# A change to a kernel

A Trainium2 kernel in raw Bass. Each change is traced through the code before it is run; then its result is given, and at the end why.

## The inputs

From the reference program:

~~~python
kernel_name = 'mk_xattn_ffn_d2_seqx_r4_f8dcd1'
~~~

The reference program's inputs, by name, type and shape:

~~~text
x: float32 [64, 128, 256]
ctx_1024: float32 [64, 128, 256]
L0_xattn_Wq: float32 [256, 1024]
L0_xattn_Wkv: float32 [256, 2048]
L0_xattn_Wo: float32 [1024, 256]
L0_xattn_ln1_w: float32 [256]
L0_xattn_ln1_b: float32 [256]
L0_xattn_ln2_w: float32 [256]
L0_xattn_ln2_b: float32 [256]
L0_ffn_router_w: float32 [16, 256]
L0_ffn_correction_bias: float32 [16]
L0_ffn_gate_w: float32 [16, 256, 64]
L0_ffn_up_w: float32 [16, 256, 64]
L0_ffn_down_w: float32 [16, 64, 256]
L0_ffn_shared_gate_w: float32 [512, 256]
L0_ffn_shared_up_w: float32 [512, 256]
L0_ffn_shared_down_w: float32 [256, 512]
L1_ffn_w1: float32 [1024, 256]
L1_ffn_conv_w: float32 [1024, 1, 3]
L1_ffn_conv_b: float32 [1024]
L1_ffn_w2: float32 [256, 1024]
~~~

## The kernel

This version passes the check below. Parts that the changes do not touch are left out, as marked.

~~~python
from contextlib import ExitStack
import numpy as np
from concourse import mybir
F32 = mybir.dt.float32
F32R = mybir.dt.float32r
BF16 = mybir.dt.bfloat16
F16 = mybir.dt.float16
ALU = mybir.AluOpType
ACT = mybir.ActivationFunctionType
AX = mybir.AxisListType
P = 128
SEQS, TOK, DIM = 64, 128, 256
# ... lines 13 to 15 left out
EXPERTS, HID, SHARED = 16, 64, 512
# ... lines 17 to 23 left out
NG = SEQS // GB
class Stage:
# ... lines 26 to 31 left out
    def sems(self, *names):
        return [self.sem(n) for n in names]
    def sb(self, n, shape, dt=F32):
        return self.ctx.enter_context(self.nc.sbuf_tensor(f"{self.name}_{n}", shape, dt))
# ... lines 36 to 38 left out
    def banks(self, n, count):
        return self.ctx.enter_context(self.nc.psum_tensor(f"{self.name}_{n}", [P, count, 512], F32))
    def __exit__(self, kind, *rest):
        return self.ctx.__exit__(kind, *rest)
class Steps:
    def __init__(self, nc, name):
        self.sem, self.count = nc.alloc_semaphore(name), 0
# ... lines 46 to 49 left out
def attention(nc, dve_step, pool_step, x_all, ident, half, ctx_norm, x, ctx, wq, wkv, wo, ln_cols):
# ... lines 51 to 65 left out
    with Stage(nc, "attention") as st:
# ... lines 67 to 93 left out
        ctx_loaded, cols_loaded = st.sems("ctx_loaded", "cols_loaded")
        const_made, w_high, w_split = st.sems("const_made", "weights_high", "weights_split")
        stats_made, rstd_made, normed = st.sems("stats_made", "rstd_made", "normed")
        turned_in, kv_scaled, kv_high, kv_split = st.sems("turned_in", "kv_scaled", "kv_high", "kv_split")
        q_made, q_high, q_split = st.sems("q_made", "q_high", "q_split")
        k_made, k_high, k_split = st.sems("k_made", "k_high", "k_split")
        v_made, v_copied = st.sems("v_made", "v_copied")
        scored, maxed, exped = st.sems("scored", "maxed", "exponentials_made")
        inverted, divided = st.sems("sums_inverted", "divided")
        p_turned, p_copied = st.sems("probs_turned", "probs_copied")
        weighed, att_high, att_split = st.sems("values_weighed", "att_high", "att_split")
        out_made, x_added = st.sems("out_made", "x_added")
# ... lines 106 to 191 left out
        def pe_program(pe):
# ... lines 193 to 252 left out
            def score(n):
# ... lines 254 to 257 left out
                banks = [take_bank("s", 2 * n + e) for e in range(2)]
# ... lines 259 to 332 left out
        def act_program(act):
            def split_inputs(b):
# ... lines 335 to 341 left out
                for k in range(KD):
# ... lines 343 to 349 left out
                    act.activation(kv_hi[p % 2][:, k, :, e, :], kv_full[k][:, :, :], ACT.Copy).then_inc(kv_high, 1)
# ... lines 351 to 357 left out
            def high_k(c):
# ... lines 359 to 361 left out
                act.activation(k_hi[c % 2][:, :, :].rearrange("p e t -> p (e t)"), bank_of("k", c)[:, :],
                               ACT.Copy, scale=1.0).then_inc(k_high, 1)
# ... lines 364 to 370 left out
            def exponentials(n):
# ... lines 372 to 374 left out
                for h in range(QH):
                    m, e = divmod(h, 2)
                    made = act.activation(prob[n % 2][:, h, :],
                                          bank_of("s", 2 * n + e)[:, m * 256:(m + 1) * 256], ACT.Exp,
                                          bias=neg_max[:, n % 2, 2 * e + m:2 * e + m + 1],
# ... lines 380 to 389 left out
            def high_weight(n):
                act.wait_ge(stage_loaded[n % STAGES], 16 * (n // STAGES + 1))
                act.activation(staged[n][1], stage_of(n), ACT.Copy).then_inc(w_high, 1)
# ... lines 393 to 558 left out
        def pool_program(pool):
            pool.memset(half[:, :], -0.5)
            pool_step(pool, pool.memset(ident[:, :], 0.0))
            pool.affine_select(out=ident[:, :], in_=ident[:, :], compare_op=ALU.not_equal, fill=1.0, base=0,
                               pattern=[[-1, P]], channel_multiplier=1).then_inc(const_made, 1)
# ... lines 564 to 600 left out
def experts(nc, dve_step, pool_step, x_all, ident, half, router, bias, gate, up, down, s_gate, s_up, s_down, shares,
# ... lines 602 to 606 left out
    with Stage(nc, "experts") as st:
# ... lines 608 to 611 left out
        bias_w = st.sb("bias", [P, EXPERTS])
# ... lines 613 to 658 left out
        below_made, w_high, w_split = st.sems("below_made", "weights_high", "weights_split")
        stats_made, rstd_made = st.sems("stats_made", "rstd_made")
        normed, turned, xT_copied, xT_high, xT_split = st.sems("normed", "turned", "xT_copied", "xT_high", "xT_split")
        logits_made, tanh_made, routed = st.sems("logits_made", "tanh_made", "routed")
        comb_turned, comb_ready, shares_stored = st.sems("combine_turned", "combine_ready", "shares_stored")
        spread_loaded = [st.sem(f"spread_loaded{m}") for m in range(RING)]
        gate_made, silu_made, up_made = st.sems("gate_made", "silu_made", "up_made")
        silu_weighed, hid_weighed, hid_high, hid_split = st.sems("silu_weighed", "hidden_weighed", "hidden_high",
                                                                 "hidden_split")
        down_made, out_added = st.sems("down_made", "out_added")
        far_measured, far_rstd_made, far_normed, far_turned, far_copied = st.sems(
            "far_measured", "far_rstd_made", "far_normed", "far_turned", "far_copied")
        norms_stored, norms_loaded, far_summed = st.sems("norms_stored", "norms_loaded", "far_summed")
        multiplied, clamped, far_stored, ctx_loaded = st.sems("multiplied", "clamped", "far_stored", "ctx_loaded")
        order = list(range(TILES, TILES + STILES)) + list(range(TILES))
        per = TILES + STILES
        N = NG * per
# ... lines 676 to 704 left out
        def sp_program(sp):
            sp.dma_start(router_w[:, :, :], router.rearrange("(k p) n -> p k n", p=P)).then_inc(small_loaded, 16)
            sp.dma_start(bias_w[:, :], bias).then_inc(small_loaded, 16)
# ... lines 708 to 744 left out
        def pe_program(pe):
# ... lines 746 to 768 left out
            def three_pass(ps, parts, w, r):
                n = 0
                for k in range(KD):
                    for l, x_ in ((parts[0], xT_hi[r]), (parts[0], xT_lo[r]), (parts[1], xT_hi[r])):
                        made = pe.matmul(ps, l[:, k, w], x_[:, k, :], start=n == 0, stop=n == 3 * KD - 1)
# ... lines 774 to 796 left out
            def down_proj(n):
# ... lines 798 to 806 left out
                for i in range(GB):
                    for j, (l, r) in enumerate(((hid_hi, 0), (hid_hi, 1), (hid_lo, 0))):
                        made = pe.matmul(out_ps[i // 2][:, (i % 2) * DIM:(i % 2 + 1) * DIM],
                                         l[n % 3][:, i * TOK:(i + 1) * TOK], down_w[r][:, m, :],
                                         start=t == 0 and i % 2 == 0 and j == 0, stop=t == per - 1 and j == 2,
                                         skip_group_check=True)
                made.then_inc(down_made, 1)
            def turn_far(g, k):
# ... lines 815 to 819 left out
                for i in range(GB):
                    made = pe.transpose(far_ps[:, i * P:(i + 1) * P], xn[:, i, k * P:(k + 1) * P], ident[:, :])
# ... lines 822 to 834 left out
            for n in range(N + 2):
                g, t = divmod(n, per)
                for k in range(KD):
                    if far_in(n, 7 + k) is not None:
                        turn_far(far_in(n, 7 + k), k)
                if far_in(n, 10) is not None:
                    multiply(far_in(n, 10))
                if n < N:
# ... lines 843 to 845 left out
                if n < N and t == 1:
# ... lines 847 to 855 left out
        def act_program(act):
            def high_weight(n):
                src, buf, hi, lo = staged[n]
                act.wait_ge(stage_loaded[n % STAGES], 16 * (n // STAGES + 1))
                act.activation(hi, buf, ACT.Copy).then_inc(w_high, 1)
            def copy_x(g, k):
# ... lines 862 to 867 left out
                act.copy(xT[:, k, :], misc[:, :]).then_inc(xT_copied, 1)
            def high_x(g):
# ... lines 870 to 873 left out
                act.activation(xT_hi[s][:, :, :], xT[:, :, :], ACT.Copy).then_inc(xT_high, 1)
# ... lines 875 to 880 left out
            def copy_weights(g):
# ... lines 882 to 886 left out
                act.copy(combT[:, :], misc[0:EXPERTS, :]).then_inc(comb_ready, 1)
# ... lines 888 to 893 left out
            def high_hidden(n):
# ... lines 895 to 897 left out
                act.activation(hid_hi[n % 3][:, :], weighed[n % 2], ACT.Copy).then_inc(hid_high, 1)
# ... lines 899 to 909 left out
            for n in range(N):
# ... lines 911 to 925 left out
                if far_in(n, 11) is not None:
                    clamp(far_in(n, 11))
            clamp(NG - 1)
        def dve_program(dve):
            tt, ts = dve.tensor_tensor, dve.tensor_scalar
            def step(made):
                dve_step(dve, made)
# ... lines 933 to 936 left out
            def measure(g):
                for i in range(GB):
                    made = dve.bn_stats(raw[:, i, :], x_all[:, GB * g + i, :])
                dve_step(dve, made)
# ... lines 941 to 943 left out
            def norm(g):
# ... lines 945 to 949 left out
                for i in range(GB):
                    made = ts(xn[:, i, :], x_all[:, GB * g + i, :], mv[:, i, 0:1], rstd[:, i:i + 1],
                              ALU.subtract, ALU.mult)
# ... lines 953 to 960 left out
            def rank_of(n, ge, gt, out):
                for i in range(GB):
                    made = tt(ge[:, i], ge[:, i], below[:, 0:n, 0:n], ALU.mult)
                step(made)
                step(tt(ge, ge, gt, ALU.max))
                step(dve.tensor_reduce(out, ge, AX.X, ALU.add))
# ... lines 967 to 971 left out
            def route_groups(g):
# ... lines 973 to 976 left out
                step(ts(sc[:, :, :], tmp[:, :, :], 0.5, 0.5, ALU.mult, ALU.add))
                step(tt(sb_[:, :, :], sc[:, :, :], bias_w[:, :].unsqueeze(1).broadcast_to([P, GB, EXPERTS]), ALU.add))
# ... lines 979 to 985 left out
                step(tt(gs[:, :, :].rearrange("p b g -> p (b g)"), tops[:, 0, :], tops[:, 3, :], ALU.add))
            def route_mask(g):
                compare(gs[:, :, :], GROUPS, gcmp[:, 0], gcmp[:, 1])
                rank_of(GROUPS, gcmp[:, 0], gcmp[:, 1], gmask[:, :, :])
                step(ts(gmask[:, :, :], gmask[:, :, :], PICK_GROUPS - 0.5, None, ALU.is_lt))
                step(ts(gneg[:, :, :], gmask[:, :, :], 1.0, BIG, ALU.subtract, ALU.mult))
                step(tt(flat(masked), flat(sb_), g4(gmask), ALU.mult))
                step(tt(flat(masked), flat(masked), g4(gneg), ALU.add))
# ... lines 994 to 997 left out
            def route_weights(g):
                step(ts(rank[:, :, :], rank[:, :, :], PICK - 0.5, None, ALU.is_lt))
                if g:
                    dve.wait_ge(comb_turned, g)
                step(tt(comb[:, :, :], sc[:, :, :], rank[:, :, :], ALU.mult))
                step(dve.tensor_reduce(wsum[:, 0, :], comb[:, :, :], AX.X, ALU.add))
                step(ts(wsum[:, 0, :], wsum[:, 0, :], 1e-20, None, ALU.add))
                step(dve.reciprocal(wsum[:, 1, :], wsum[:, 0, :]))
                tt(comb[:, :, :], comb[:, :, :], wsum[:, 1, :].unsqueeze(2).broadcast_to([P, GB, EXPERTS]), ALU.mult
                   ).then_inc(routed, 1)
            route = (route_groups, route_mask, route_compare, route_rank, route_weights)
            def weigh_hidden(n):
                s = n % 2
                dve.wait_ge(silu_made, n + 1)
                if is_routed(n):
                    turns, m = divmod(spreads(n), RING)
                    dve.wait_ge(spread_loaded[m], 32 * (turns + 1))
                    tt(silu[s][:, :], silu[s][:, :], spread[:, m, :], ALU.mult).then_inc(silu_weighed, 1)
# ... lines 1016 to 1019 left out
                tt(weighed[s], silu[s][:, :], u_ps[s][:, :], ALU.mult).then_inc(hid_weighed, 1)
            def add_out(g):
                dve.wait_ge(down_made, per * (g + 1))
                for i in range(2):
                    xs = x_all[:, GB * g + 2 * i:GB * g + 2 * i + 2, :].rearrange("p b d -> p (b d)")
                    made = tt(xs, xs, out_ps[i][:, :], ALU.add)
                made.then_inc(out_added, 1)
            def measure_far(g):
# ... lines 1028 to 1030 left out
                dve_step(dve, made)
# ... lines 1032 to 1034 left out
            def norm_far(g):
# ... lines 1036 to 1039 left out
                dve_step(dve, dve.scalar_tensor_tensor(far_norm[:, 0, :], far_mv[:, :, 1], float(DIM), far_rstd[:, :],
                                                       ALU.mult, ALU.mult))
                tt(far_norm[:, 1, :], far_norm[:, 0, :], far_rstd[:, :], ALU.mult)
                for i in range(GB):
                    made = ts(xn[:, i, :], x_all[:, GB * g + i, :], far_mv[:, i, 0:1], far_rstd[:, i:i + 1],
                              ALU.subtract, ALU.mult)
                made.then_inc(far_normed, 1)
            def copy_far(g, k):
# ... lines 1048 to 1053 left out
                ts(xT[:, k, :], far_ps[:, :], -2.0, None, ALU.mult).then_inc(far_copied, 1)
            def add_norms(g):
# ... lines 1056 to 1060 left out
                for i in range(GB):
                    cols = slice(i * TOK, (i + 1) * TOK)
                    made = dve.scalar_tensor_tensor(far[:, i, :], far_ps[:, cols],
                                                    ctx_norm[:, GB * g + i:GB * g + i + 1], norm_row[:, i, :],
                                                    ALU.add, ALU.add)
# ... lines 1066 to 1074 left out
            for n in range(N + 2):
                g, t = divmod(n, per)
                if far_in(n, 6) is not None:
                    norm_far(far_in(n, 6))
                for k in range(KD):
                    if far_in(n, 7 + k) is not None:
                        copy_far(far_in(n, 7 + k), k)
                if far_in(n, 11) is not None:
                    add_norms(far_in(n, 11))
                if n < N:
# ... lines 1085 to 1097 left out
                if far_in(n, 3) is not None:
# ... lines 1099 to 1104 left out
        def pool_program(pool):
            pool_step(pool, pool.memset(below[:, :, :], 1.0))
            pool.affine_select(out=below[:, :, :], in_=below[:, :, :], compare_op=ALU.is_gt, fill=0.0, base=0,
                               pattern=[[1, EXPERTS], [-1, EXPERTS]], channel_multiplier=0).then_inc(below_made, 1)
            def inverse_std(g):
                pool.wait_ge(stats_made, g + 1)
                pool_step(pool, pool.tensor_scalar(var_eps[:, :], mv[:, :, 1], EPS, None, ALU.add))
# ... lines 1112 to 1121 left out
            def inverse_std_far(g):
                pool.wait_ge(far_measured, g + 1)
                pool_step(pool, pool.tensor_scalar(far_var_eps[:, :], far_mv[:, :, 1], EPS, None, ALU.add))
# ... lines 1125 to 1127 left out
            for n in range(N):
# ... lines 1129 to 1134 left out
                if far_in(n, 3) is not None:
# ... lines 1136 to 1143 left out
class ConvWeights:
    def __init__(self, nc, st, w1T, w2T, conv_w, conv_b, ctx):
# ... lines 1146 to 1154 left out
        self.loaded, self.consts_set, self.summed, self.total, self.mean_made, self.inverted, self.ternary = st.sems(
            "loaded", "consts_set", "summed", "total", "mean_made", "inverted", "ternary")
        self.act_step = Steps(nc, "weights_act_step")
    def scratch(self, st):
# ... lines 1159 to 1163 left out
        self.two = st.sb("w_two", [P, 1])
        self.ps = st.bank("w_total")
# ... lines 1166 to 1173 left out
        for i in range(2):
            sp.dma_start(self.ctx_sb[i][:, :, :], self.ctx[GB * i:GB * i + GB].rearrange("b t d -> t b d")
                         ).then_inc(self.loaded, 16)
    def set_consts(self, pool):
        pool.memset(self.below[:, :], 1.0 - ROUND)
        pool.memset(self.two[:, :], 2.0)
        pool.memset(self.ones[:, :], 1.0).then_inc(self.consts_set, 1)
    def add_up(self, pe):
        pe.wait_ge(self.consts_set, 1)
        pe.wait_ge(self.summed, 1)
        pe.matmul(self.ps[:, 0:2], self.ones[:, :], self.sums[:, :], start=True, stop=True).then_inc(self.total, 1)
    def means(self, dve):
        dve.wait_ge(self.total, 1)
        dve.tensor_scalar(self.mean[:, :], self.ps[:, 0:2], 1.0 / (DIM * CONV_HID), 1e-5, ALU.mult, ALU.max
                          ).then_inc(self.mean_made, 1)
        dve.wait_ge(self.mean_made, 1)
        dve.reciprocal(self.inv[:, :], self.mean[:, :]).then_inc(self.inverted, 1)
    def sum_up(self, act, n):
        if not n:
            act.wait_ge(self.loaded, 96)
        made = act.activation(self.junk[:, :], self.raw[:, n, :], ACT.Abs, accum_out=self.sums[:, n:n + 1])
        if n:
            made.then_inc(self.summed, 1)
        else:
            self.act_step(act, made)
    def make_ternary(self, act, n, step):
        dst = (self.w1q[:, :, :].rearrange("p k n -> p (k n)"), self.w2q[:, :, :].rearrange("p m n -> p (m n)"))[n]
        w = self.raw[:, n, :]
        if step == 0:
            act.wait_ge(self.inverted, 1)
            act.wait_ge(self.consts_set, 1)
            self.act_step(act, act.activation(w, w, ACT.Copy, scale=self.inv[:, n:n + 1], bias=ROUND))
        if step == 1:
            self.act_step(act, act.activation(w, w, ACT.Relu, bias=self.below[:, 0:1]))
        if step == 2:
            self.act_step(act, act.activation(w, w, ACT.Relu, scale=-1.0, bias=self.two[:, 0:1]))
        if step == 3:
            act.activation(dst, w, ACT.Copy, scale=-1.0, bias=1.0).then_inc(self.ternary, 1)
def align(nc, dve_step, pool_step, dist, entries, weights, ident):
    N, LAG, CH = TOK, 2, 16
    W = N // 2
    SLOTS = N + LAG + 1
    CHUNKS = N // CH
    RING = 2 * CH
    HC = CH // 4
    PIECE = 8
    LOADS = ((0, 8), (8, 32), (32, 64), (64, 128))
    lanes = [slice(0, SEQS), slice(SEQS, 2 * SEQS)]
# ... lines 1222 to 1246 stand in the diff
            for c, (a, b) in enumerate(LOADS):
                for h in range(2):
                    sp.dma_start(cost[lanes[h], 1 + h * LAG + a:1 + h * LAG + b, 1:], dist[:, a:b, h * W:(h + 1) * W]
                                 ).then_inc(loaded[c], 16)
# ... lines 1251 to 1279 stand in the diff
                if c == 2:
                    weights.add_up(pe)
        def act_program(act):
            def hand_over(t):
                act.wait_ge(row_made, t + 1)
                act.copy(best[lanes[1], place(t + LAG), 0:1], cost[lanes[0], t + 1, W:W + 1]).then_inc(handed, 1)
            def root(p):
                for c, (a, b) in enumerate(LOADS):
                    if PIECE * p == a:
                        act.wait_ge(loaded[c], 32)
                a = 1 + PIECE * p
                b = min(a + PIECE, SLOTS)
                if not p:
                    act.activation(cost[lanes[0], a:b, 1:], cost[lanes[0], a:b, 1:], ACT.Sqrt)
                    made = act.activation(cost[lanes[1], a + LAG:b, 1:], cost[lanes[1], a + LAG:b, 1:], ACT.Sqrt)
                elif PIECE * p < N:
                    made = act.activation(cost[:, a:b, 1:], cost[:, a:b, 1:], ACT.Sqrt)
# ... lines 1297 to 1311 stand in the diff
                hand_over(t)
                if t % PIECE == 3:
                    root(t // PIECE + 1)
                c, r = divmod(t - CH - 1, CH)
                if c < 0:
                    continue
                if r == 0 or r == 10:
                    n = 2 * c + r // 10
                    if n in (4, 5):
# ... lines 1321 to 1342 stand in the diff
            pool.memset(best[:, place(0):place(0) + LAG, :], BIG)
            pool.memset(cost[lanes[0], 1:1 + N, 0:1], 0.0)
            pool_step(pool, pool.memset(cost[lanes[0], 1 + N:1 + N + LAG, :], BIG))
            pool.memset(best[lanes[0], place(0), 1:2], 0.0)
            pool.memset(cost[lanes[1], 1 + LAG:1 + LAG + N, 0:1], 0.0)
            pool.memset(cost[lanes[1], 1:1 + LAG, :], BIG).then_inc(edges_set, 1)
            pool.wait_ge(edges_set, 1)
            weights.set_consts(pool)
# ... lines 1351 to 1382 stand in the diff
                half = lanes[0] if t < LAG else lanes[1] if t >= N else slice(0, P)
                at = place(t)
                if t:
                    dve.wait_ge(row_made, t)
                    dve_step(dve, dve.tensor_tensor(best[half, at, 1:], cost[half, t, 1:], cost[half, t, 0:W], ALU.min))
                if t >= LAG:
                    dve.wait_ge(handed, t - LAG + 1)
                dve.tensor_tensor_scan(cost[half, t + 1, :], best[half, at, :], cost[half, t + 1, :], BIG, ALU.min,
                                       ALU.add).then_inc(row_made, 1)
                if t % CH == LAG - 1 and t >= CH:
                    dve.wait_ge(row_made, t + 1)
                    compare(t // CH - 1)
                if t % CH == LAG + 9 and t >= CH:
                    trace(t // CH - 1)
                if t == 63:
                    weights.means(dve)
            trace(CHUNKS - 1)
            for i in reversed(range(N)):
                h, k = i % 2, i // 2
                if i == N - 1 or i == N - 1 - CH // 2:
                    dve.wait_ge(risen, 2 * CHUNKS - (i == N - 1))
                dve_step(dve, dve.scalar_tensor_tensor(junk[lanes[h], 1:], columns[lanes[h], 1:],
                                                       path[lanes[h], i + 1:i + 2], rise[lanes[h], k, 1:], ALU.is_le,
                                                       ALU.mult, accum_out=path[lanes[1 - h], i:i + 1]))
            dve.tensor_copy(entries[0:SEQS, 1::2], path[lanes[0], 1::2])
            dve_step(dve, dve.tensor_copy(entries[0:SEQS, 0::2], path[lanes[1], 0::2]))
        with nc.Block() as block:
            block.sync(sp_program)
            block.tensor(pe_program)
            block.scalar(act_program)
            block.vector(dve_program)
            block.gpsimd(pool_program)
def conv_ffn(nc, dve_step, pool_step, x_all, ident, half, ctx, entries, weights, out):
    TILES = CONV_HID // P
    NT = NG * TILES
    w1q, w2q, w_mean, ones, cw, cb, ctx_sb = (weights.w1q, weights.w2q, weights.mean, weights.ones, weights.cw,
                                              weights.cb, weights.ctx_sb)
    with Stage(nc, "conv") as st:
        column = st.sb("column", [P, TOK])
        bounds = st.sb("path_bounds", [P, 2, SEQS])
        off_middle = st.sb("off_middle", [P, SEQS])
        neg_reach = st.sb("neg_reach", [P, SEQS])
        gap = [st.sb(f"gap{i}", [P, GB, TOK]) for i in range(2)]
        path_sb = [st.sb(f"path{i}", [P, GB, TOK]) for i in range(2)]
        raw = st.sb("raw_stats", [P, GB, 6])
        mv = st.sb("mean_var", [P, GB, 2])
        var_eps = st.sb("var_eps", [P, GB])
        rstd = st.sb("rstd", [P, GB])
# ... lines 1431 to 1455 left out
        ramp_made, bounds_made, bounds_copied = st.sems("ramp_made", "bounds_made", "bounds_copied")
        middles_made, distance_made, gap_made, path_made, expanded, x_added = st.sems(
            "middles_made", "distance_made", "gap_made", "path_made", "expanded", "x_added")
        stats_made, rstd_made = st.sems("stats_made", "rstd_made")
        normed, units_made, scaled_up, quantised = st.sems("normed", "x_units_made", "x_scaled_up", "x_quantised")
        x_turned, turned_high, x_ready = st.sems("x_turned", "turned_high", "x_ready")
        h_made, mid_made, side_made, conv_done, side_added, silu_done = st.sems(
            "hidden_made", "middle_made", "side_made", "conv_done", "side_added", "silu_done")
        h_turned, h_maxed, q2_made, q2_turned = st.sems("hidden_turned", "hidden_maxed", "q2_made", "q2_turned")
        h_scaled = st.sem("h_scaled")
        pool_rounded, act_rounded, dve_rounded = st.sems("pool_rounded", "act_rounded", "dve_rounded")
        out_made, out_weighed, finished, last_finished = st.sems("out_made", "out_weighed", "finished", "last_finished")
# ... lines 1468 to 1483 left out
        def sp_program(sp):
# ... lines 1485 to 1500 left out
            for half_ in range(2):
                rows = slice(2 * half_, 2 * half_ + 2)
                sp.wait_ge(last_finished, half_ + 1)
                sp.dma_start(out[GB * LAST + 2 * half_:GB * LAST + 2 * half_ + 2].rearrange("b t d -> t b d"),
                             x_out[LAST % 2][:, rows, :]).then_inc(stored[LAST % 2], 16)
            for s in range(2):
                sp.wait_ge(stored[s], 16 * (NG // 2) + (16 if s == LAST % 2 else 0))
        def pe_program(pe):
            def turn_entries():
                for n in range(2):
                    made = pe.transpose(ex_ps[:, n * SEQS:(n + 1) * SEQS], entries[:, 1 - n:1 - n + TOK],
                                        ident[0:SEQS, 0:SEQS])
# ... lines 1513 to 1531 left out
            def turn(g, k):
# ... lines 1533 to 1537 left out
                for i in range(GB):
                    made = pe.transpose(turn_bank(g, k)[:, i * P:(i + 1) * P], xn[g % 2][:, i, k * P:(k + 1) * P], ident[:, :])
                made.then_inc(x_turned, 1)
            def hidden(n):
                g, m = divmod(n, TILES)
                s = g % 2
                ps = h_ps[n % 3]
# ... lines 1545 to 1550 left out
                for k in range(KD):
                    for part in (xT_hi, xT_lo):
                        made = pe.matmul(ps[:, :], w1q[:, k, m * P:(m + 1) * P], part[s][:, k, :],
                                         start=k == 0 and part is xT_hi, stop=k == KD - 1 and part is xT_lo)
                made.then_inc(h_made, 1)
            def turn_hidden(n):
# ... lines 1557 to 1560 left out
                for i in range(GB):
                    made = pe.transpose(hT_ps[:, i * P:(i + 1) * P], act_h[g % 2][:, m, i * TOK:(i + 1) * TOK],
                                        ident[:, :])
                made.then_inc(h_turned, 1)
            def spread_scale(g):
# ... lines 1566 to 1568 left out
                for i in range(GB):
                    made = pe.transpose(b_ps[:, i * TOK:(i + 1) * TOK], q2[:, i:i + 1].broadcast_to([P, P]),
                                        ident[:, :])
# ... lines 1572 to 1618 left out
        def act_program(act):
            def copy_bounds():
                act.wait_ge(bounds_made, 1)
                act.copy(bounds[:, :, :], ex_ps[:, 0:2 * SEQS].rearrange("p (a b) -> p a b", a=2)
                         ).then_inc(bounds_copied, 1)
            def path_distance(g, rows=range(GB)):
# ... lines 1625 to 1627 left out
                for i in rows:
                    made = act.activation(gap[s][:, i, :], column[:, :], ACT.Abs,
                                          bias=off_middle[:, GB * g + i:GB * g + i + 1])
                made.then_inc(distance_made, 1)
            def path_gap(g, rows=range(GB), step=None):
                s = g % 2
                act.wait_ge(distance_made, g + 2 if step is None else step)
                for i in rows:
                    made = act.activation(gap[s][:, i, :], gap[s][:, i, :], ACT.Relu,
                                          bias=neg_reach[:, GB * g + i:GB * g + i + 1])
                made.then_inc(gap_made, 1)
            def path_entry(g, rows=slice(0, GB), step=None):
                s = g % 2
                act.wait_ge(gap_made, g + 2 if step is None else step)
                if g >= 2:
                    act.wait_ge(expanded, 2 * (g - 1))
                act.activation(path_sb[s][:, rows, :], gap[s][:, rows, :], ACT.Relu, scale=-4.0, bias=ones[:, 0:1]
                               ).then_inc(path_made, 1)
            def normalise(g):
# ... lines 1647 to 1650 left out
                for i in range(GB):
                    made = act.activation(x[:, i, :], x_all[:, GB * g + i, :], ACT.Identity, scale=rstd[:, i:i + 1],
                                          bias=shift[:, i:i + 1])
                made.then_inc(normed, 1)
            def scale_up(g):
                x = xn[g % 2]
                act.wait_ge(units_made, g + 1)
                for i in range(GB):
                    made = act.activation(x[:, i, :], x[:, i, :], ACT.Copy, scale=q1[:, i:i + 1], bias=ROUND)
                made.then_inc(scaled_up, 1)
            def leading_part(g, k):
# ... lines 1662 to 1665 left out
                act.activation(xT_hi[s][:, k, :], turn_bank(g, k)[:, :], ACT.Copy).then_inc(turned_high, 1)
            def taps(n):
# ... lines 1668 to 1672 left out
                act.activation(acc[n % 4][:, :, :], h, ACT.Identity, scale=cw[:, m, 1:2], bias=cb[:, m:m + 1]
# ... lines 1674 to 1676 left out
                act.activation(side[n % 2][:, :, :], h, ACT.Copy, scale=cw[:, m, 2:3]).then_inc(side_made, 1)
# ... lines 1678 to 1685 left out
            def weigh_out(g, half_):
# ... lines 1687 to 1690 left out
                for i in range(2):
                    b = 2 * half_ + i
                    made = act.activation(x_out[s][:, b, :], o_ps[:, i * DIM:(i + 1) * DIM], ACT.Copy,
                                          scale=inv2[s][:, b:b + 1])
                made.then_inc(out_weighed, 1)
            def round_tile(n):
# ... lines 1697 to 1699 left out
                weights.act_step(act, act.activation(t, t, ACT.Copy, bias=ROUND))
                if g >= 2:
                    act.wait_ge(out_made, 2 * (g - 1))
                act.activation(hq[g % 2][:, m, :], t, ACT.Copy, bias=-ROUND).then_inc(act_rounded, 1)
# ... lines 1704 to 1747 left out
        def dve_program(dve):
            def middles():
                dve.wait_ge(bounds_copied, 1)
                dve_step(dve, dve.tensor_tensor(off_middle[:, :], bounds[:, 0, :], bounds[:, 1, :], ALU.add))
                dve.tensor_tensor(neg_reach[:, :], bounds[:, 1, :], bounds[:, 0, :], ALU.subtract)
                dve_step(dve, dve.tensor_scalar(off_middle[:, :], off_middle[:, :], -0.5, None, ALU.mult))
                dve.tensor_scalar(neg_reach[:, :], neg_reach[:, :], 0.5, None, ALU.mult).then_inc(middles_made, 1)
            def add_expanded(g, half_):
# ... lines 1756 to 1758 left out
                dve.tensor_tensor(xs, xs, expand_bank(g, half_)[:, :], ALU.add).then_inc(x_added, 1)
# ... lines 1760 to 1762 left out
                dve_step(dve, made)
# ... lines 1764 to 1769 left out
            def first_normalise():
                dve.wait_ge(rstd_made, 1)
                for i in range(GB):
                    made = dve.tensor_scalar(xn[0][:, i, :], x_all[:, i, :], mv[:, i, 0:1], rstd[:, i:i + 1],
                                             ALU.subtract, ALU.mult)
                made.then_inc(normed, 1)
            def first_scale_up():
                for i in range(GB):
                    made = dve.tensor_scalar(xn[0][:, i, :], xn[0][:, i, :], q1[:, i:i + 1], ROUND, ALU.mult, ALU.add)
                made.then_inc(scaled_up, 1)
            def find_scale(g):
                dve.wait_ge(normed, g + 1)
                dve_step(dve, dve.tensor_reduce(amax[:, :], xn[g % 2][:, :, :], AX.X, ALU.max,
                                                apply_absolute_value=True))
                dve_step(dve, dve.tensor_scalar(inv1[:, :], amax[:, :], 1e-5, 1.0 / 127.0, ALU.max, ALU.mult))
                dve.tensor_scalar(x_unit[:, :], inv1[:, :], w_mean[:, 0:1], None, ALU.mult)
                dve.reciprocal(q1[:, :], inv1[:, :]).then_inc(units_made, 1)
                dve.wait_ge(units_made, g + 1)
            def whole_units(g):
                x = xn[g % 2]
                dve.wait_ge(scaled_up, g + 1)
                for i in range(GB):
                    made = dve.tensor_scalar(x[:, i, :], x[:, i, :], ROUND, x_unit[:, i:i + 1], ALU.subtract, ALU.mult)
# ... lines 1793 to 1798 left out
            def tap(n):
# ... lines 1800 to 1803 left out
                dve.scalar_tensor_tensor(a[:, :, 1:], h[:, :, 0:TOK - 1], cw[:, n % TILES, 0:1], a[:, :, 1:],
                                         ALU.mult, ALU.add).then_inc(conv_done, 1)
# ... lines 1806 to 1809 left out
            def hidden_scale(g):
                s = g % 2
                dve.wait_ge(h_maxed, TILES * (g + 1))
                dve_step(dve, dve.tensor_reduce(amax2[:, :], hmax[:, :, :], AX.X, ALU.max))
                dve_step(dve, dve.tensor_scalar(amax2[:, :], amax2[:, :], 1e-5, 1.0 / 127.0, ALU.max, ALU.mult))
# ... lines 1815 to 1819 left out
                dve_step(dve, dve.tensor_scalar(inv2[s][:, :], amax2[:, :], w_mean[:, 1:2], None, ALU.mult))
            def scale_tile(n):
# ... lines 1822 to 1824 left out
                dve.tensor_tensor(t, t, b_ps[:, :], ALU.mult).then_inc(h_scaled, 1)
            def round_tile(n):
# ... lines 1827 to 1829 left out
                dve.tensor_scalar(hq[g % 2][:, m, :], act_h[g % 2][:, m, :], ROUND, ROUND, ALU.add, ALU.subtract
# ... lines 1831 to 1885 left out
        def pool_program(pool):
            pool.iota(column[:, :], pattern=[[1, TOK]], base=0, channel_multiplier=0,
                      allow_small_or_imprecise_dtypes=True).then_inc(ramp_made, 1)
            def inverse_std(g):
# ... lines 1890 to 1895 left out
                pool.tensor_tensor(shift[:, :], neg_mean[:, :], rstd[:, :], ALU.mult).then_inc(rstd_made, 1)
# ... lines 1897 to 1909 left out
            def finish(g, half_):
                s = g % 2
                rows = slice(2 * half_, 2 * half_ + 2)
# ... lines 1913 to 1936 left out
def build(nc, x, ctx, ctxT, wq, wkv, wo, ln_cols, router, bias, gate, up, down, s_gate, s_up, s_down,
# ... lines 1938 to 1941 left out
    dve_step, pool_step = Steps(nc, "dve_step"), Steps(nc, "pool_step")
    with nc.sbuf_tensor("x_all", [P, SEQS, DIM], F32) as x_all, \
            nc.sbuf_tensor("ident", [P, P], F32) as ident, nc.sbuf_tensor("minus_half", [P, 4], F32) as half, \
            nc.sbuf_tensor("ctx_norm", [P, SEQS], F32) as ctx_norm:
# ... lines 1946 to 1948 left out
        with nc.sbuf_tensor("path_entries", [SEQS, TOK + 1], F32) as entries, Stage(nc, "weights") as st:
# ... lines 1950 to 1987 left out
~~~

## The check

Each version is built for the chip and then run in the instruction-level simulator with its race detector on. The run must end, and the outputs must be finite and agree with the reference within bounds. A version can fail by a data race, a semaphore race, a deadlock, NaN or inf, wrong values, a read of memory that it has not written, or a refusal by the build. The simulator fills memory that was never written with NaN and refuses most reads of bytes that still belong to an earlier tile. The race detector takes semaphore waits and drains, with what follows from them, as order. Queue order serves between TensorE's matmuls and transposes, except in the row-tile case below; on another engine it does not order a compute instruction's write after an earlier compute instruction's read, whatever the distance. It also counts as data races, when nothing orders them, two engines on one PSUM bank and 32-partition quadrant, reads included; two matmuls from different row tiles of one tiling mode into one bank and quadrant; and two Pool instructions in which different Q7 cores both read or both write the same 16 partitions, the cores being counted from each operand's start partition. A wait on an engine's compute instruction covers its earlier compute instructions. Most reads of SBUF or PSUM bytes last written under another tensor's name are refused, padding included.

## Change 1, to the kernel above

~~~diff
--- before.py
+++ after.py
@@ -1222,25 +1222,26 @@
     with Stage(nc, "align") as st:
         cost = st.sb("cost", [P, SLOTS, W + 1])
         best = st.sb("best", [P, RING, W + 1])
-        falls = st.sb("falls", [P, CH + LAG, W], BF16)
+        falls = st.sb("falls", [P, SLOTS, W], BF16)
         left = st.sb("left", [P, SLOTS, W], BF16)
-        moved = st.sb("moved", [P, SLOTS, W], BF16)
-        left_rows = st.sb("left_rows", [P, 2, HC * N], BF16)
-        back = st.sb("back", [P, 2 * HC, N], BF16)
+        places = st.sb("places", [P, HC, N], BF16)
+        goes_on = st.sb("goes_on", [P, 2, HC, N], BF16)
+        entered = st.sb("entered", [P, 2 * HC, N], BF16)
         rise = st.sb("rise", [P, N // 2, N], F16)
         columns = st.sb("columns", [P, N])
         junk = st.sb("products", [P, N])
         path = st.sb("path", [P, N + 1])
         plus = st.sb("ident_16", [P, P], BF16)
         minus = st.sb("minus_ident_16", [P, P], BF16)
+        minus_half = st.sb("minus_half_ident", [P, P], BF16)
+        minus_far = st.sb("minus_far_ident", [P, P], BF16)
         weights.scratch(st)
-        left_ps = st.banks("left_ps", 2)
-        moved_ps = st.banks("moved_ps", 2)
+        entry_ps = st.banks("entry_ps", 2)
         rise_ps = st.banks("rise_ps", 2)
         loaded = [st.sem(f"dist_loaded{c}") for c in range(len(LOADS))]
         edges_set, rooted, row_made, handed = st.sems("edges_set", "rooted", "row_made", "handed_over")
-        compared, gathered, copied, scanned, differed, risen = st.sems(
-            "compared", "gathered", "left_copied", "scanned", "differed", "risen")
+        consts_made, places_made, compared, gathered, scanned, differed, risen = st.sems(
+            "consts_made", "places_made", "compared", "gathered", "scanned", "differed", "risen")
         def place(t):
             return (t - LAG) % RING
         def sp_program(sp):
@@ -1251,29 +1252,33 @@
             weights.load(sp)
         def pe_program(pe):
             def gather(c):
-                pe.wait_ge(compared, c + 2)
+                pe.wait_ge(compared, c + 1)
                 if c:
                     pe.wait_ge(scanned, c)
-                for ps, flags in ((left_ps, left), (moved_ps, moved)):
-                    for h in range(2):
-                        for s in range(2):
-                            for b in range(2):
+                for b in range(2):
+                    pe.matmul(entry_ps[:, b, :], plus[:, :], places[:, :, :].rearrange("p r j -> p (r j)"),
+                              start=True, stop=False, skip_group_check=True)
+                    for weight, flags in ((minus_far, left), (minus_half, falls)):
+                        for h in range(2):
+                            for s in range(2):
                                 a = c * CH + 2 * HC * b + h + 1 + s * LAG
                                 made = pe.matmul(
-                                    ps[lanes[h], b, :].rearrange("p (r j) -> p r j", r=HC)[:, :, s * W:(s + 1) * W],
-                                    plus[:, s * SEQS:(s + 1) * SEQS], flags[:, a:a + 2 * HC - 1:2, :],
-                                    start=True, stop=True)
-                    made.then_inc(gathered, 1)
+                                    entry_ps[lanes[h], b, :].rearrange("p (r j) -> p r j", r=HC)[
+                                        :, :, s * W:(s + 1) * W],
+                                    weight[:, s * SEQS:(s + 1) * SEQS], flags[:, a:a + 2 * HC - 1:2, :],
+                                    start=False, stop=flags is falls, skip_group_check=True)
+                made.then_inc(gathered, 1)
             def differ(c):
                 pe.wait_ge(scanned, c + 1)
                 if c:
                     pe.wait_ge(risen, 2 * c)
                 for b in reversed(range(2)):
                     ps = rise_ps[:, b, 0:HC * (N - 1)].rearrange("p (r j) -> p r j", r=HC)
-                    pe.matmul(ps, plus[:, :], back[:, b * HC:(b + 1) * HC, 0:N - 1], start=True, stop=False)
-                    pe.matmul(ps, minus[:, :], back[:, b * HC:(b + 1) * HC, 1:], start=False, stop=True
+                    pe.matmul(ps, plus[:, :], entered[:, b * HC:(b + 1) * HC, 1:], start=True, stop=False)
+                    pe.matmul(ps, minus[:, :], entered[:, b * HC:(b + 1) * HC, 0:N - 1], start=False, stop=True
                               ).then_inc(differed, 1)
-            pe.wait_ge(compared, 1)
+            pe.wait_ge(consts_made, 1)
+            pe.wait_ge(places_made, 1)
             for c in range(CHUNKS):
                 gather(c)
                 differ(c)
@@ -1297,15 +1302,10 @@
                 else:
                     made = act.activation(cost[lanes[1], a:b, 1:], cost[lanes[1], a:b, 1:], ACT.Sqrt)
                 made.then_inc(rooted, 1)
-            def copy_left(c, b):
-                act.wait_ge(gathered, 2 * c + 1)
-                if c:
-                    act.wait_ge(scanned, c)
-                act.copy(left_rows[:, b, :], left_ps[:, b, :]).then_inc(copied, 1)
             def rises(c, b):
                 act.wait_ge(differed, 2 * c + 2 - b)
                 act.activation(rise[:, (2 * c + b) * HC:(2 * c + b + 1) * HC, 1:],
-                               rise_ps[:, b, 0:HC * (N - 1)].rearrange("p (r j) -> p r j", r=HC), ACT.Copy, bias=1.0
+                               rise_ps[:, b, 0:HC * (N - 1)].rearrange("p (r j) -> p r j", r=HC), ACT.Copy
                                ).then_inc(risen, 1)
             root(0)
             for t in range(N):
@@ -1321,22 +1321,20 @@
                         weights.sum_up(act, n - 4)
                     if n >= 6:
                         weights.make_ternary(act, *divmod(n - 6, 4))
-                if r == 6:
-                    copy_left(c, 0)
-                if r == 8:
-                    copy_left(c, 1)
                 if r == 14:
                     rises(c, 1)
                 if r == 15:
                     rises(c, 0)
             rises(CHUNKS - 2, 0)
-            for b in range(2):
-                copy_left(CHUNKS - 1, b)
             for b in reversed(range(2)):
                 rises(CHUNKS - 1, b)
         def pool_program(pool):
             pool.iota(columns[:, :], pattern=[[1, N]], base=0, channel_multiplier=0,
                       allow_small_or_imprecise_dtypes=True)
+            pool.iota(places[:, :, :], pattern=[[0, HC], [1, N]], base=0, channel_multiplier=0,
+                      allow_small_or_imprecise_dtypes=True)
+            pool.memset(goes_on[:, :, :, 1:], 1.0)
+            pool.memset(goes_on[:, :, :, 0:1], 0.0).then_inc(places_made, 1)
             pool.memset(cost[:, 0, :], BIG)
             pool.memset(path[:, N:N + 1], N - 1.0)
             pool.memset(best[:, 0:place(0), 0:1], BIG)
@@ -1351,32 +1349,30 @@
         def dve_program(dve):
             def compare(c):
                 a = c * CH
-                f = 0 if not c else LAG
-                dve.tensor_tensor(falls[:, f:, :], cost[:, a + f:a + CH + LAG, 0:W], cost[:, a + f:a + CH + LAG, 1:],
-                                  ALU.is_le)
+                f = a + 1 if not c else a + LAG + 1
                 rows = slice(a + LAG + 1, a + LAG + 1 + CH)
                 p = place(a + LAG)
+                dve.tensor_tensor(falls[:, f:a + LAG + 1 + CH, :], cost[:, f - 1:a + CH + LAG, 0:W],
+                                  cost[:, f - 1:a + CH + LAG, 1:], ALU.is_le)
                 if not c:
                     dve.tensor_tensor(left[:, 1:1 + LAG, :], cost[:, 1:1 + LAG, 0:W],
                                       best[:, place(0):place(0) + LAG, 1:], ALU.is_lt)
-                dve_step(dve, dve.tensor_tensor(left[:, rows, :], cost[:, rows, 0:W], best[:, p:p + CH, 1:], ALU.is_lt))
-                if not c:
-                    dve.scalar_tensor_tensor(moved[:, 1:1 + LAG, :], falls[:, 0:LAG, :], 0.5, left[:, 1:1 + LAG, :],
-                                             ALU.mult, ALU.max)
-                dve.scalar_tensor_tensor(moved[:, rows, :], falls[:, LAG:, :], 0.5, left[:, rows, :], ALU.mult, ALU.max
-                                         ).then_inc(compared, 1)
+                dve.tensor_tensor(left[:, rows, :], cost[:, rows, 0:W], best[:, p:p + CH, 1:], ALU.is_lt
+                                  ).then_inc(compared, 1)
             def trace(c):
-                dve.wait_ge(gathered, 2 * c + 2)
-                dve.wait_ge(copied, 2 * c + 2)
+                dve.wait_ge(gathered, c + 1)
                 if c:
                     dve.wait_ge(differed, 2 * c)
-                dve.tensor_tensor_scan(back[:, :, :].rearrange("p r j -> p (r j)"),
-                                       left_rows[:, :, :].rearrange("p b n -> p (b n)"),
-                                       moved_ps[:, :, :].rearrange("p b n -> p (b n)"), 0.0, ALU.mult, ALU.add
+                dve.tensor_tensor_scan(entered[:, :, :].rearrange("p r j -> p (r j)"),
+                                       goes_on[:, :, :, :].rearrange("p b r j -> p (b r j)"),
+                                       entry_ps[:, :, :].rearrange("p b n -> p (b n)"), 0.0, ALU.mult, ALU.max
                                        ).then_inc(scanned, 1)
-            dve_step(dve, dve.tensor_copy(plus[:, :], ident[:, :]))
-            dve.tensor_scalar(minus[:, :], ident[:, :], -1.0, None, ALU.mult).then_inc(compared, 1)
+            dve.tensor_copy(plus[:, :], ident[:, :])
+            dve.tensor_scalar(minus_half[:, :], ident[:, :], -0.5, None, ALU.mult)
+            dve.tensor_scalar(minus_far[:, :], ident[:, :], -2.0 * N, None, ALU.mult)
+            dve.tensor_scalar(minus[:, :], ident[:, :], -1.0, None, ALU.mult).then_inc(consts_made, 1)
             dve.wait_ge(edges_set, 1)
+            dve.wait_ge(places_made, 1)
             for t in range(N + LAG):
                 if t % PIECE == 0:
                     dve.wait_ge(rooted, t // PIECE + 1)
~~~

### Trace

1. The hunks, in order.
   - Allocation: `falls` grows to `[P, SLOTS, W]`. `moved`, `left_rows` and `back` go. `places`, `goes_on`, `entered`, `minus_half` and `minus_far` arrive. `left_ps` and `moved_ps` (2 banks each) become `entry_ps` (2 banks). Semaphore `copied` goes; `consts_made` and `places_made` arrive.
   - PE `gather`: one identity matmul of `places`, then accumulating matmuls of `left` and `falls`; `gathered` counts 1 per chunk.
   - PE `differ`: operand order swapped; the opening waits change.
   - ACT: `copy_left` removed, and the bias of 1.0 dropped from `rises`.
   - Pool: an iota into `places` and two memsets of `goes_on`.
   - DVE: `compare` without `moved`, `trace` as a mult/max scan, new constants, a wait on `places_made`.

2. Space. SLOTS = 131, W = 64, HC = 4. `falls` goes from 2304 to 16768 B, `moved` frees 16768, `left_rows` frees 2048, `places` takes 1024, `goes_on` 2048, the two identities 512; `entered` equals `back`. SBUF falls by 768 B and PSUM by two banks.

3. Constants. Four DVE writes end with `.then_inc(consts_made, 1)`, and PE does `pe.wait_ge(consts_made, 1)`. Do the first three need their own increment? The check lets a wait on an engine's compute instruction cover its earlier compute instructions, and all four are compute. The values 1, -0.5, -256 and -1 are exact in bf16.

4. `places` and `goes_on`. The iota pattern `[[0, HC], [1, N]]` fills [128, 4, 128] with 0..127 per row, exact in bf16. The memsets fill columns 1.. with 1.0 and column 0 with 0.0: disjoint bytes, together the whole tensor, all from partition 0, so each Q7 core keeps its own partitions. The last one raises `places_made`; both PE and DVE wait for 1 before use. Every byte is written before its first read.

5. `compare`, indices.
   - c = 0: f = 1, `falls[1:19]` from `cost[0:18]`, 18 rows each. `left` gets rows 1..2 and 3..18.
   - c = 3: a = 48, f = 51, `falls[51:67]` from `cost[50:66]`, 16 rows.
   - c = 7: a = 112, rows 115..130 from cost 114..129; 130 is the last slot.
   
   Row r of `falls` now pairs with row r of `left`, the pairing that `moved` formed before.

6. The old `dve_step` after `left` is gone; can a later DVE write of `best` race with that read? compare(0) at t = 17 reads slots 0..15 and, for the first rows, 30 and 31. Slot 30 is rewritten at t = 32, slot 0 at t = 34. At t = 19 the DVE does `dve.wait_ge(row_made, t)`, which needs the scan of t = 18, issued after compare(0). That wait covers the read long before the rewrite. Scan t = 18 writes cost row 19, outside the rows read. `falls` is now written once per row, so it has no reuse hazard.

7. `gather` indices. a = 16c + 8b + h + 1 + 2s. For c = 0 the range runs from 1 to 12, four rows at step 2, the last being 18: written by compare(0), which raises `compared` to 1, the value `c + 1` waits for. For c = 7 the largest a is 124, rows 124, 126, 128, 130, and the slice end 131 equals SLOTS. The contraction takes all 128 partitions; `compare` writes all 128, so no NaN enters through the zero weights.

8. Accumulation. The first matmul, `start=True`, writes 128 × 512 fp32, exactly one bank, setting the bits in all four quadrants. Eight further matmuls with `start=False` hit 64 partitions × [4, 64] columns. Does any of them clear those bits? The Trainium skill's PSUM page says that among matmuls only a `first_mm` one clears them, over the bank and quadrants written; the only such one comes first, and the next bank is separate. Each element gets j - 256·left - 0.5·falls. The four `falls` matmuls, with `stop=True`, cover both lanes and both column halves.

9. The scan: state = max(goes_on · state, entry). Old: back = left · back + max(0.5·falls, left). Where left = 0, the new entry is at least j - 0.5 while the state is at most j - 1, so the result is j - 0.5·falls = j - back. Where left = 1, the entry is at most -129, and the state carries, again j - back. Is bf16 enough? 127.5 = 255/2 takes eight significant bits, so every output is exact.

10. Column 0: the state becomes 0, and max(0, -0.5) gives 0 where the old form meant -0.5. Does that change a rise? In row 1, `cost[:, 0, :]` is BIG, so falls = 1 everywhere; `best` is BIG beyond its first column, so left = 1 from j = 1 on. The whole row is constant, 0 in place of -0.5, and its differences remain 0. In later rows lane 0's column 0 scans to BIG, which is not at or below a finite cost, so falls[0] = 0 and left[0] = 0. The difference cancels.

11. `differ` gives entered[j] - entered[j-1] = 1 + back[j-1] - back[j]; the old bias of 1.0 is contained in it, so dropping it in `rises` agrees.

12. Reuse. gather(c) waits `scanned` c before writing `entry_ps`, so the scan has left both banks. trace(c) waits `gathered` c + 1 and `differed` 2c before overwriting `entered`. differ(c) waits `scanned` c + 1 and `risen` 2c. `copy_left` was the only ACT reader of the old banks, so its waits leave with their access. ACT's handover still waits `row_made`, which orders `best`.

13. Deadlock? compare(0) comes at t = 17, gather(0) follows, trace(0) at t = 27, differ(0) follows, and ACT's rises(0, 1) stands at t = 31. Chunk 7: compare at t = 129, the last trip, then `trace(CHUNKS - 1)` and the final rises. `add_up` at c = 2 needs sums that ACT issues by t = 59, before `means` at t = 63. Each wait has an earlier producer.

14. Operands: the scan takes one SBUF and one PSUM tensor, both from partition 0, 1024 elements each, so the one-PSUM-input rule holds. Pool touches SBUF alone. The Trainium skill does not say whether the scan takes the mult/max pair, nor whether iota writes bf16; that residue is small.

15. Weighing: no fault follows from the lines. The riskiest new access is the accumulation onto `entry_ps` beside the scan that reads it, closed by `pe.wait_ge(scanned, c)` and `dve.wait_ge(gathered, c + 1)`. The forecast is that the version passes.

Verdict before the run: it passes the check (chance of passing: 88 in 100).

### Result

The version passed the check. It also gave the right result on a Trainium2 chip.

## Why change 1 passed

A near version failed with a data race:

~~~text
RaceCondition: Serialization hazard (Pool instruction with Q7 core 0 writing SBUF partitions 64-79 then Pool instruction with Q7 core 4 writing SBUF partitions 64-79): the earlier instruction is Pool instruction #800 and engine Pool is only synchronized with Pool instructions through #797 when the current instruction issues; two Q7 cores both reading, or both writing, the same 16 SBUF partitions at the same time can corrupt data and hang the Pool engine (seen on trn2 hardware). Make the Pool engine wait for the earlier instruction's completion before it issues the current one.
Earlier instruction:
[cut]
~~~

From that version to this one:

~~~diff
--- before.py
+++ after.py
@@ -1332,4 +1332,8 @@
             pool.iota(columns[:, :], pattern=[[1, N]], base=0, channel_multiplier=0,
                       allow_small_or_imprecise_dtypes=True)
+            pool.iota(places[:, :, :], pattern=[[0, HC], [1, N]], base=0, channel_multiplier=0,
+                      allow_small_or_imprecise_dtypes=True)
+            pool.memset(goes_on[:, :, :, 1:], 1.0)
+            pool.memset(goes_on[:, :, :, 0:1], 0.0).then_inc(places_made, 1)
             pool.memset(cost[:, 0, :], BIG)
             pool.memset(path[:, N:N + 1], N - 1.0)
@@ -1341,8 +1345,4 @@
             pool.memset(cost[lanes[1], 1 + LAG:1 + LAG + N, 0:1], 0.0)
             pool.memset(cost[lanes[1], 1:1 + LAG, :], BIG).then_inc(edges_set, 1)
-            pool.iota(places[:, :, :], pattern=[[0, HC], [1, N]], base=0, channel_multiplier=0,
-                      allow_small_or_imprecise_dtypes=True)
-            pool_step(pool, pool.memset(goes_on[:, :, :, 1:], 1.0))
-            pool.memset(goes_on[:, :, :, 0:1], 0.0).then_inc(places_made, 1)
             pool.wait_ge(edges_set, 1)
             weights.set_consts(pool)
~~~

The easiest place to break was the position of three new Pool instructions: the iota on `places` and the two memsets of `goes_on`, all starting at partition 0. The memsets on `cost[lanes[1], ...]` start at partition 64, so Q7 core 0 writes partitions 64-79 there. In an instruction starting at 0, core 4 writes them.

The near version issued the iota right after `pool.memset(cost[lanes[1], 1:1 + LAG, :], BIG).then_inc(edges_set, 1)` and before `pool.wait_ge(edges_set, 1)`. Its message reports core 0, then core 4, writing 64-79, with #800 earlier and Pool synchronized only through #797. Three memsets follow the `pool_step`, so the pair is likely that last `lanes[1]` memset and the iota; the text naming the pair is cut.

Here the three instructions precede every `lanes[1]` memset. Their neighbours start at 0, and `pool_step(pool, pool.memset(cost[lanes[0], 1 + N:1 + N + LAG, :], BIG))` completes them before the start moves to 64. `pool.wait_ge(edges_set, 1)` then guards the return to partition 0 in `set_consts`. The deciding rule comes from the message: two Pool instructions whose different cores write the same 16 partitions need a completion wait. The GPSIMD page agrees that consecutive Pool instructions are no barrier between cores.

The trace in hindsight. Step 4 came nearest to the deciding place. It noted that the new Pool writes start at partition 0, but never compared them with the later `lanes[1]` memsets or named the `pool_step` between. Step 15 put the main risk in `entry_ps`, so the Pool hazard was closed only in part. The recount agrees: 768 B saved, `falls[1:19]`, largest `gather` index 124 with last row 130, `compare(0)` at t = 17. The result settles step 14's doubts: the scan takes mult/max, and the iota into bf16 `places` is accepted and right, on the chip as well.

To carry over. When Pool instructions are added among Pool writes with start partitions 0 and 64, compare the start partition of each with that of every earlier Pool write that Pool is not yet synchronized with, not the neighbour's alone, and find a completion wait, such as a `pool_step`, or a drain between any two whose starts differ and whose partitions overlap.
